# A change to a kernel

A Trainium2 kernel in raw Bass. Each change is traced through the code before it is run; then its result is given, and at the end why.

## The inputs

The reference program's inputs, by name, type and shape:

~~~text
L0_attn_x: float32 [1, 2048, 128]
L0_attn_wq: float32 [128, 128]
L0_attn_w_down: float32 [128, 64]
L0_attn_wk_up: float32 [64, 128]
L0_attn_wv_up: float32 [64, 128]
L0_attn_wo: float32 [128, 128]
L0_ffn_in_proj_w: float32 [384, 128]
L0_ffn_in_proj_b: float32 [384]
L0_ffn_out_proj_w: float32 [128, 128]
L0_ffn_out_proj_b: float32 [128]
L0_ffn_ln1_g: float32 [128]
L0_ffn_ln1_b: float32 [128]
L0_ffn_ln2_g: float32 [128]
L0_ffn_ln2_b: float32 [128]
L0_ffn_wg: float32 [128, 8]
L0_ffn_w1: float32 [8, 128, 512]
L0_ffn_b1: float32 [8, 512]
L0_ffn_w2: float32 [8, 512, 128]
L0_ffn_b2: float32 [8, 128]
~~~

## The kernel

This version passes the check below. Parts that the changes do not touch are left out, as marked.

~~~python
from contextlib import ExitStack
import numpy as np
import concourse.bass as bass
from concourse import mybir
from concourse.alu_op_type import AluOpType as ALU
ACT = mybir.ActivationFunctionType
AX = mybir.AxisListType.X
F32 = mybir.dt.float32
BF16 = mybir.dt.bfloat16
I32 = mybir.dt.int32
P = 128
D = 128
S = 2048
T = S // P
G = 4
GT = T // G
GW = GT * P
E = 8
FF = 512
FC = FF // P
CAP = S // E
H = 16
HD = D // H
NG = 4
GH = H // NG
PAGE = 32
PAGES = S // PAGE
EPS = 1e-5
SCALE = float(HD) ** -0.5
SAFE = 40.0
MASKED = -1e30
Q_PIECE = (2, 0, 0, 0, 1, 1)
K_PIECE = (0, 1, 0, 2, 0, 1)
HALF = P // 2
PAIRS = H // 2
SHIFT_ROW = len(Q_PIECE) * HD
MASK_ROW = SHIFT_ROW + 3
PER_TILE = P // PAGE
USED = MASK_ROW + GT * (PER_TILE - 1)
VW = HD + 1
VC = 32
assert USED <= HALF
def score_units(c):
    whole = [(0, 1), (2, 3)]
    units = []
    for j in range(GT * c):
        units.append([[[(h, j, GW * c, GW, 0)] for h in pair] for pair in whole])
    j, q = GT * c, GW * c
    units.append([[[(h, j, q, 4 * P, 0)] for h in pair] for pair in whole])
    units.append([[[(h, j + 1, q + P, 3 * P, 0), (h, j + 3, q + 3 * P, P, 3 * P)] for h in pair] for pair in whole])
    units.append([[[(h, j + 2, q + 2 * P, 2 * P, 0), (h + 2, j + 2, q + 2 * P, 2 * P, 2 * P)] for h in (0, 1)]])
    return units
BLOCKS = [(c, g) for c in range(G) for g in range(NG)]
GROUPS = [(k, group) for k, (c, _) in enumerate(BLOCKS) for group in score_units(c)]
UNITS = [(k, m, banks) for m, (k, group) in enumerate(GROUPS) for banks in group]
FIRST_UNIT = [min(n for n, unit in enumerate(UNITS) if unit[1] == m) for m in range(len(GROUPS))]
LAST_UNIT = [max(n for n, unit in enumerate(UNITS) if unit[1] == m) for m in range(len(GROUPS))]
LAST_GROUP = [max(m for m, group in enumerate(GROUPS) if group[0] == k) for k in range(len(BLOCKS))]
SLOTS = 3
PB = 8
OB = 2
LAG = 2
TE = GT * E
ORDER = (
# ... lines 65 to 85 left out
def steps(n, engine):
    return [(word[0], int(word[1:])) for word in ORDER[n][engine].split()]
def build(nc, a, out):
    with ExitStack() as ctx:
        def sb(name, shape, dt=F32):
            return ctx.enter_context(nc.sbuf_tensor(name, shape, dt))
        def sem(name):
            return ctx.enter_context(nc.semaphore(name))
        ps = ctx.enter_context(nc.psum_tensor("ps", [P, 8, 512], F32))
# ... lines 95 to 132 left out
        def rows(k):
            return arena[:, S * k:S * (k + 1)].rearrange("p (t d) -> p t d", d=D)
# ... lines 135 to 143 left out
        pexp = arena[:, 6144:14336].rearrange("p (b n) -> p b n", b=PB)
        rope = arena[:, 6144:10240].rearrange("p (b k n) -> p b k n", b=2, k=4)
        square = arena[:, 10240:12288].bitcast(BF16).rearrange("p (w n) -> p w n", w=2 * G)
        shift = arena[0:H, 9216:11264]
# ... lines 148 to 162 left out
        v_st = sb("v_st", [P, T, H, VW])
# ... lines 164 to 176 left out
        piece_dram = nc.dram_tensor("piece_dram", [2, len(Q_PIECE), HD, 2, PAIRS, S], BF16).ap()
        shift_dram = nc.dram_tensor("shift_dram", [H, S], F32).ap()
        row_dram = nc.dram_tensor("row_dram", [H, S], BF16).ap()
        shift3_dram = nc.dram_tensor("shift3_dram", [3, H, S], BF16).ap()
# ... lines 181 to 196 left out
        z_part, x_new = sem("z_part"), sem("x_new")
        proj_mm, rope_part, rotated, high_piece, rest_ready, mid_piece, low_piece = (sem(n) for n in
            ("proj_mm", "rope_part", "rotated", "high_piece", "rest_ready", "mid_piece", "low_piece"))
        v_mm, v_ready, v_ones, piece_out, o_clear = (sem(n) for n in ("v_mm", "v_ready", "v_ones", "piece_out", "o_clear"))
        max_in, max_mm, max_read, top_mm, top_ready, top_out = (sem(n) for n in
            ("max_in", "max_mm", "max_read", "top_mm", "top_ready", "top_out"))
        squared, norm_mm, bound, beyond_mm, flag_ready, true_shift = (sem(n) for n in
            ("squared", "norm_mm", "bound", "beyond_mm", "flag_ready", "true_shift"))
        row_out, shift_in, shift3_out, shift_out = (sem(n) for n in ("row_out", "shift_in", "shift3_out", "shift_out"))
        score_mm, exp_done, pv_done = sem("score_mm"), sem("exp_done"), sem("pv_done")
# ... lines 207 to 211 left out
        CHAIN, BIAS, MISC = 4, 6, 7
        def cols(g):
            return slice(GW * g, GW * (g + 1))
        def bank_tiles(b):
            return ps[:, b, :].rearrange("p (t d) -> p t d", d=D)
        def rows_of(v, n=GT):
            return v.unsqueeze(1).to_broadcast([P, n, D])
        def group(g):
            return slice(GT * g, GT * (g + 1))
        def by_head(w):
            return w.rearrange("p (pair two d) -> p d two pair", two=2, d=HD)
        def by_half(w):
            return w.rearrange("p (d two pair) -> p d two pair", two=2, d=HD)
        def normed_groups(kind):
            return {ROWS: 0, LN2: G - 1}.get(kind, G)
        SMALL, MHA, ROUTE, FOLD = 3, 6, 4, 2
        PACK_DMAS, SHIFT_DMAS = 4, 2
        STORE_DMAS = len(set(Q_PIECE))
        BOUNDS, BOUND_NORMS, BOUND_SHIFT = 7, 2, 5
        @block.sync
        def _(sp):
            def load_x(g):
                sp.dma_start(x_tm[:, group(g), :],
                             a["x"][cols(g), :].rearrange("(t p) d -> p t d", p=P)).then_inc(x_in[g], 16)
# ... lines 236 to 255 left out
            for i, dst in enumerate((cos, sin)):
                sp.dma_start(dst, a["rope"][i]).then_inc(rope_in, 16)
            sp.wait_ge(prep_mm, PREP_MM)
            sp.wait_ge(prep_dve, PREP_DVE)
# ... lines 260 to 263 left out
            def load_packed(from_pairs, pairs, where, done):
                for side in range(2):
                    for half in range(2):
                        src = piece_dram[side, :, :, half, from_pairs, where].rearrange("b d p n -> (b d) p n")
                        sp.dma_start(packed[HALF * half:HALF * half + SHIFT_ROW, side, pairs, where], src).then_inc(done, 16)
            def load_shift_row(g):
                sp.wait_ge(row_out, 16 * (g + 1))
                if g == 0:
                    sp.wait_ge(template_in, 16 * 2 * 2)
                for half in range(2):
                    at = HALF * half + SHIFT_ROW
                    sp.dma_start(packed[at:at + 1, 0, :, cols(g)],
                                 row_dram[PAIRS * half:PAIRS * (half + 1), cols(g)].unsqueeze(0)).then_inc(packed_in[g], 16)
# ... lines 277 to 293 left out
            beyond_safe = sp.value_load(flag[0:1, 0:1], min_val=0, max_val=H)
            with sp.If(beyond_safe > 0):
                for g in range(G):
                    sp.wait_ge(packed_in[g], 16 * (PACK_DMAS + SHIFT_DMAS))
                for half in range(2):
                    at = HALF * half + SHIFT_ROW
                    none = a["template"][0, 0:1].bitcast(BF16).unsqueeze(1).to_broadcast([1, GH // 2, S])
                    sp.dma_start(packed[at:at + 1, 0, 0:GH // 2, :], none).then_inc(max_in, 16)
                sp.sem_inc(top_out, 16)
                with sp.Fori(0, NG) as g:
                    sp.wait_ge(top_mm, g + 1)
                    load_packed(bass.ds(g * (GH // 2), GH // 2), slice(0, GH // 2), slice(0, S), max_in)
                    sp.wait_ge(top_ready, g + 2)
                    dst = shift_dram[bass.ds(g * GH, GH), :].rearrange("h (t p) -> (h t) p", p=P)
                    sp.dma_start(dst, topT[:, :]).then_inc(top_out, 16)
                sp.wait_ge(top_out, 16 + 16 * NG)
                for half in range(2):
                    sp.dma_start(shift[PAIRS * half:PAIRS * (half + 1), :],
                                 shift_dram.rearrange("(p two) n -> two p n", two=2)[half]).then_inc(shift_in, 16)
                sp.wait_ge(top_mm, 1 + NG)
                load_packed(slice(0, GH // 2), slice(0, GH // 2), slice(0, S), max_in)
                sp.wait_ge(max_in, 16 * (SHIFT_DMAS + PACK_DMAS * (NG + 1)))
                sp.wait_ge(true_shift, 4)
                sp.dma_start(shift3_dram.rearrange("k h n -> h k n"), shift3).then_inc(shift3_out, 16)
                sp.wait_ge(shift3_out, 16)
                for half in range(2):
                    at = HALF * half + SHIFT_ROW
                    sp.dma_start(packed[at:at + 3, 0, :, :],
                                 shift3_dram[:, PAIRS * half:PAIRS * (half + 1), :]).then_inc(shift_out, 16)
                sp.wait_ge(shift_out, 16 * 2)
            for g in range(G):
                sp.wait_ge(x_new, 2 * G + g + 1)
                sp.dma_start(out[cols(g), :].rearrange("(t p) d -> p t d", p=P),
                             x_tm[:, GT * g:GT * (g + 1), :]).then_inc(stored, 16)
            sp.wait_ge(stored, 16 * G)
        @block.gpsimd
        def _(pool):
            def ln_rsqrt(kind, n, g):
                t, q, with_offset = group(g), G * n + g, g < normed_groups(kind)
                pool.wait_ge(ln_stats[kind], q + 1)
                pool.tensor_scalar(var_eps[:, t], mv[:, t, 1], EPS, None, ALU.add).then_inc(ln_var[kind], 1)
                if with_offset:
                    pool.tensor_scalar(neg_mean[:, t], mv[:, t, 0], -1.0, None, ALU.mult).then_inc(ln_offset[kind], 1)
                pool.wait_ge(ln_var[kind], q + 1)
                pool.tensor_tensor(rstd[:, t], var_eps[:, t], neg_half[:], ALU.pow).then_inc(ln_rstd[kind], 1)
                if with_offset:
                    pool.wait_ge(ln_rstd[kind], q + 1)
                    pool.wait_ge(ln_offset[kind], 2 * (normed_groups(kind) * n + g) + 1)
                    pool.tensor_tensor(offset[:, t], neg_mean[:, t], rstd[:, t], ALU.mult).then_inc(ln_offset[kind], 1)
            pool.memset(neg_half[:], -0.5).then_inc(prep_pool, 1)
            pool.wait_ge(prep_pool, 1)
            def feed_forward(n):
                for step, g in steps(n, "pool"):
                    if step == "X":
                        ln_rsqrt(ROWS, n, g)
                    elif step == "P":
                        ln_rsqrt(LN1, n, g)
                    elif step == "Z":
                        ln_rsqrt(LN2, n, g)
                    elif step == "F" and n == 0:
                        ln_rsqrt(ATTN, n, g)
                    elif step == "D":
                        pool.wait_ge(const_in, 16 * SMALL)
                        pool.tensor_scalar(lnb[:], lnb[:], 0.5, None, ALU.mult).then_inc(prep_pool, 1)
                        pool.wait_ge(prep_pool, 2)
                    elif step == "B":
                        pool.wait_ge(x_new if n else x_in[g], G + g + 1 if n else 16)
                        pool.tensor_tensor(xb[:, group(g), :], x_tm[:, group(g), :], rows_of(lnb[:, 1, :]),
                                           ALU.add).then_inc(xb_ready, 1)
                    elif step == "E":
                        t, k = g, T * n + g
                        pool.wait_ge(pair_ready, k + 1)
                        if t >= 2:
                            pool.wait_ge(z_ready, k - 1)
                        q = quad[:, t % 2, :]
                        pool.tensor_tensor(q, pair[:, t % 2, 0:2 * D], pair[:, t % 2, 2 * D:4 * D],
                                           ALU.add).then_inc(quad_ready, 1)
                        pool.wait_ge(quad_ready, 2 * k + 1)
                        pool.tensor_tensor(q[:, 0:D], q[:, 0:D], q[:, D:2 * D], ALU.add).then_inc(quad_ready, 1)
                        pool.wait_ge(quad_ready, 2 * k + 2)
                        if t % GT == 0:
                            pool.wait_ge(bias_read, G * n + t // GT + 1)
                        pool.tensor_tensor(y[:, t, :], q[:, 0:D], base[:, t, :], ALU.add).then_inc(z_ready, 1)
            feed_forward(0)
            pool.memset(v_st[:, :, :, HD:VW], 1.0).then_inc(v_ones, 1)
            for w in range(2 * G):
                pool.wait_ge(rope_part, 2 * w + 2)
                if w >= 2:
                    pool.wait_ge(rest_ready, w - 1)
                    pool.wait_ge(squared, w - 1)
                pool.tensor_tensor(rope[:, w % 2, 2, :], rope[:, w % 2, 0, :], rope[:, w % 2, 1, :],
                                   ALU.add).then_inc(rotated, 1)
            feed_forward(1)
        @block.scalar
        def _(act):
            def normalise(kind, n, g, src, dst):
                act.wait_ge(ln_offset[kind], 2 * (normed_groups(kind) * n + g) + 2)
                for t in range(GT * g, GT * (g + 1)):
                    ins = nc.scalar.activation(dst[:, t, :], src[:, t, :], ACT.Identity,
                                               bias=offset[:, t:t + 1], scale=rstd[:, t:t + 1])
                ins.then_inc(normed[kind], 1)
            def copy_turned(kind, n, g, bank, dst):
                act.wait_ge(turned[kind], G * n + g + 1)
                nc.scalar.activation(dst[:, cols(g)], ps[:, bank, :], ACT.Copy).then_inc(copied[kind], 1)
            def feed_forward(n):
                for step, g in steps(n, "act"):
                    q, bank = G * n + g, CHAIN + g % 2
                    if step == "U":
                        copy_turned(OUT, 0, g, g % 2, oT)
                    elif step == "A":
                        copy_turned(ROWS, n, g, bank, xT)
                    elif step == "M":
                        normalise(LN1, n, g, y, y)
                    elif step == "C":
                        act.wait_ge(route_in, 16 * ROUTE)
                        act.wait_ge(turned[Y1], q + 1)
                        nc.scalar.activation(y1T[:, cols(g)], ps[:, bank, :], ACT.Identity,
                                             bias=g1c[:, 1:2], scale=g1c[:, 0:1]).then_inc(copied[Y1], 1)
                    elif step == "L":
                        act.wait_ge(logit_sub, q + 1)
                        nc.scalar.activation(expo[:, group(g), :], logit[:, group(g), :], ACT.Exp).then_inc(exp_ready, 1)
                    elif step == "D":
                        act.wait_ge(prep_mm, 4 + g)
                        nc.scalar.activation(w12[:, 512 * g:512 * (g + 1)], ps[:, g, :], ACT.Copy).then_inc(prep_act, 1)
                    elif step == "K":
                        act.wait_ge(coef_mm, q + 1)
                        nc.scalar.activation(coefT[:, g, :], ps[0:TE, MISC, P * (2 + g % 2):P * (3 + g % 2)],
                                             ACT.Copy).then_inc(coefT_ready, 1)
                    elif step == "B":
                        act.wait_ge(bias_mm, q + 1)
                        nc.scalar.activation(base[:, group(g), :], bank_tiles(BIAS), ACT.Copy).then_inc(bias_read, 1)
                    elif step == "E":
                        t, k = g, T * n + g
                        act.wait_ge(high_mm, k + 1)
                        act.wait_ge(coef_ready, G * n + t // GT + 1)
                        if t >= 2:
                            act.wait_ge(pair_ready, k - 1)
                        for e in range(E // 2, E):
                            cut = slice(D * (e - E // 2), D * (e - E // 2 + 1))
                            ins = nc.scalar.activation(prod[:, t % 2, cut], ps[:, t % 2, cut], ACT.Copy,
                                                       scale=coef[:, t, e:e + 1])
                        ins.then_inc(high_ready, 1)
                    elif step == "V":
                        normalise(LN2, n, g, y, y)
                    elif step == "S":
                        normalise(ATTN, n, g, x_tm, xn)
                    elif step == "T":
                        copy_turned(ATTN, n, g, bank, xT)
            feed_forward(0)
            def take_values(g):
                act.wait_ge(v_mm, g + 1)
                nc.scalar.activation(v_st[:, group(g), :, 0:HD],
                                     ps[:, 4 * (g % 2) + 1, :].rearrange("p (t h d) -> p t h d", h=H, d=HD),
                                     ACT.Copy).then_inc(v_ready, 1)
            for w in range(2 * G + 1):
                if w < 2 * G:
                    act.wait_ge(rotated, w + 1)
                    nc.scalar.activation(piece[:, w % 2, 0, cols(w // 2)], rope[:, w % 2, 2, :],
                                         ACT.Copy).then_inc(high_piece, 1)
                    nc.scalar.activation(square[:, w, :], rope[:, w % 2, 2, :], ACT.Square).then_inc(squared, 1)
                if w >= 1:
                    act.wait_ge(rest_ready, w)
                    nc.scalar.activation(piece[:, (w - 1) % 2, 1, cols((w - 1) // 2)], rope[:, (w - 1) % 2, 3, :],
                                         ACT.Copy).then_inc(mid_piece, 1)
                if w >= 2 and w % 2 == 0:
                    take_values(w // 2 - 1)
            for n in range(len(UNITS)):
                act.wait_ge(score_mm, n + 1)
                if n >= PB:
                    act.wait_ge(pv_done, UNITS[n - PB][1] + 1)
                at = 2 * (n % SLOTS)
                nc.scalar.activation(pexp[:, n % PB, :], ps[:, at:at + 2, :].rearrange("p b n -> p (b n)"), ACT.Exp,
                                     scale=SCALE).then_inc(exp_done, 1)
            feed_forward(1)
        @block.vector
        def _(dve):
            def ln_stats_of(kind, n, g, src):
                for t in range(GT * g, GT * (g + 1)):
                    ins = dve.bn_stats(stats[:, t, :], src[:, t, :])
                ins.then_inc(ln_part[kind], 1)
                dve.wait_ge(ln_part[kind], G * n + g + 1)
                for t in range(GT * g, GT * (g + 1)):
                    ins = dve.bn_aggr(mv[:, t, :], stats[:, t, :])
                ins.then_inc(ln_stats[kind], 1)
            def by_expert(bank_cols, g):
                return ps[:, MISC, bank_cols + TE * g:bank_cols + TE * (g + 1)].rearrange("p (t e) -> p t e", e=E)
            def over_experts(v, g):
                return v[:, group(g)].unsqueeze(2).to_broadcast([P, GT, E])
            def feed_forward(n):
                for step, g in steps(n, "dve"):
                    q, tt = G * n + g, group(g)
                    if step == "O":
                        dve.wait_ge(out_mm, g + 1)
                        dve.tensor_tensor(x_tm[:, tt, :], x_tm[:, tt, :], bank_tiles(2 + g % 2), ALU.add).then_inc(x_new, 1)
                    elif step == "X":
                        dve.wait_ge(x_new if n else x_in[g], G + g + 1 if n else 16)
                        ln_stats_of(ROWS, n, g, x_tm)
                    elif step == "W":
                        dve.wait_ge(mha_in, 16 * MHA)
                        dve.tensor_copy(bv_rep, bv.to_broadcast([P, D])).then_inc(prep_dve, 1)
                        dve.wait_ge(prep_mm, 2)
                        dve.tensor_tensor(w_mha[:], ps[:, BIAS, 0:D], ident[:], ALU.add).then_inc(prep_dve, 1)
                        dve.tensor_tensor(b_mha[:], ps[:, BIAS, D:2 * D], ob_rep, ALU.add).then_inc(prep_dve, 1)
                        dve.wait_ge(prep_mm, 3)
                        dve.tensor_copy(w_mha[:], ps[:, BIAS, 2 * D:3 * D]).then_inc(prep_dve, 1)
                    elif step == "P":
# ... lines 500 to 503 left out
                        for t in range(GT * g, GT * (g + 1)):
                            ins = dve.scalar_tensor_tensor(y[:, t, :], ps[:, CHAIN + g % 2, D * (t % GT):D * (t % GT + 1)],
                                                           rstd[:, t:t + 1], b_mha[:], ALU.mult, ALU.add)
                        ins.then_inc(mha_read, 1)
                        dve.wait_ge(mha_read, q + 1)
# ... lines 509 to 515 left out
                    elif step == "R":
                        if n == 0:
                            dve.wait_ge(route_in, 16 * ROUTE)
                        dve.wait_ge(exp_ready, q + 1)
                        dve.tensor_reduce(row_sum[:, tt], expo[:, tt, :], AX, ALU.add).then_inc(route, 1)
                        dve.scalar_tensor_tensor(ranked[:, tt, :], expo[:, tt, :], 1.0, rank[:, tt, :],
                                                 ALU.is_ge, ALU.mult).then_inc(route, 1)
# ... lines 523 to 534 left out
                                                 ALU.is_le, ALU.mult).then_inc(kept, 1)
                        dve.wait_ge(kept, q + 1)
                        dve.tensor_tensor(coef[:, tt, :], pick[:, tt, :], over_experts(gate, g), ALU.mult).then_inc(coef_ready, 1)
                        dve.wait_ge(coef_ready, q + 1)
                    elif step == "D":
                        dve.wait_ge(fold_in, 16 * FOLD)
                        dve.wait_ge(prep_mm, 6)
                        dve.tensor_tensor(b12_cols, ps[:, 2, 0:E].unsqueeze(1).to_broadcast([P, GT, E]),
                                          b2_t.unsqueeze(1).to_broadcast([P, GT, E]), ALU.add).then_inc(prep_dve, 1)
                    elif step == "H":
                        dve.wait_ge(prep_mm, 7)
                        dve.wait_ge(const_in, 16 * SMALL)
                        dve.tensor_tensor(b12_big[:], ps[0:TE, 2, P:2 * P].unsqueeze(1).to_broadcast([TE, GT, D]),
                                          tile_is[:].unsqueeze(2).to_broadcast([TE, GT, D]), ALU.mult).then_inc(prep_dve, 1)
                        dve.wait_ge(prep_mm, 8)
                        dve.tensor_copy(by_half(wkv[:, 0, :]), by_head(ps[:, 3, 0:D]))
                        dve.tensor_copy(wkv[:, 1, :], ps[:, 3, D:2 * D]).then_inc(prep_dve, 1)
                    elif step == "E":
                        t, k = g, T * n + g
                        dve.wait_ge(low_mm, k + 1)
                        dve.wait_ge(high_ready, k + 1)
                        if t >= 2:
                            dve.wait_ge(quad_ready, 2 * (k - 2) + 1)
                        for e in range(E // 2):
                            ins = dve.scalar_tensor_tensor(pair[:, t % 2, D * e:D * (e + 1)],
                                                           ps[:, 2 + t % 2, D * e:D * (e + 1)], coef[:, t, e:e + 1],
                                                           prod[:, t % 2, D * e:D * (e + 1)], ALU.mult, ALU.add)
                        ins.then_inc(pair_ready, 1)
                    elif step == "Z":
                        dve.wait_ge(z_ready, T * n + GT * (g + 1))
                        ln_stats_of(LN2, n, g, y)
                    elif step == "F":
                        if g < G - 1:
                            dve.wait_ge(normed[LN2], (G - 1) * n + g + 1)
                            dve.tensor_tensor(y[:, tt, :], y[:, tt, :], rows_of(lnb[:, 0, :]), ALU.mult).then_inc(z_part, 1)
                            dve.wait_ge(z_part, q + 1)
                            dve.wait_ge(xb_ready, q + 1)
                            dve.tensor_tensor(x_tm[:, tt, :], y[:, tt, :], xb[:, tt, :], ALU.add).then_inc(x_new, 1)
                        else:
                            dve.wait_ge(ln_stats[LN2], q + 1)
                            for t in range(GT * g, GT * (g + 1)):
                                ins = dve.scalar_tensor_tensor(y[:, t, :], y[:, t, :], mv[:, t, 0:1], lnb[:, 0, :],
                                                               ALU.subtract, ALU.mult)
                            ins.then_inc(z_part, 1)
                            dve.wait_ge(z_part, q + 1)
                            dve.wait_ge(ln_rstd[LN2], q + 1)
                            dve.wait_ge(xb_ready, q + 1)
                            for t in range(GT * g, GT * (g + 1)):
                                ins = dve.scalar_tensor_tensor(x_tm[:, t, :], y[:, t, :], rstd[:, t:t + 1], xb[:, t, :],
                                                               ALU.mult, ALU.add)
                            ins.then_inc(x_new, 1)
                        if n == 0:
                            dve.wait_ge(x_new, g + 1)
                            ln_stats_of(ATTN, n, g, x_tm)
            feed_forward(0)
            dve.wait_ge(att_in, 16 * 5)
            dve.tensor_copy(by_half(wq[:]), by_head(wqo[:, 0, :])).then_inc(prep_dve, 1)
            dve.wait_ge(prep_dve, PREP_DVE + 1)
            for k, w in enumerate((wq[:], wkv[:, 0, :])):
                even_odd = w.rearrange("p (n two head) -> p n two head", two=2, head=H)
                to = wsw[:, k, :].rearrange("p (n two head) -> p n two head", two=2, head=H)
                dve.tensor_scalar(to[:, :, 0, :], even_odd[:, :, 1, :], -1.0, None, ALU.mult).then_inc(prep_dve, 1)
                dve.tensor_copy(to[:, :, 1, :], even_odd[:, :, 0, :]).then_inc(prep_dve, 1)
            dve.wait_ge(rope_in, 16 * 2)
            dve.memset(bound_k[:, 0:1], 0.0)
            dve.memset(worst[:, 0:1], 0.0)
            def bound_rows(g):
                at = BOUNDS * g
                norms = [ps[0:H, 4 * (g % 2) + 2 * side, :] for side in range(2)]
                for side in range(2):
                    dve.wait_ge(norm_mm, 2 * g + side + 1)
                    dve.tensor_reduce(longest[:, side, g:g + 1], norms[side], AX, ALU.max).then_inc(bound, 1)
                dve.wait_ge(bound, at + 2)
                dve.tensor_tensor(bound_k[:, g + 1:g + 2], bound_k[:, g:g + 1], longest[:, 1, g:g + 1], ALU.max).then_inc(bound, 1)
                dve.wait_ge(bound, at + 3)
                dve.tensor_scalar(line[:, g:g + 1], bound_k[:, g + 1:g + 2], -0.51, None, ALU.mult).then_inc(bound, 1)
                dve.wait_ge(bound, at + 4)
                dve.tensor_scalar(shift_row[:, cols(g)], norms[0], -0.51, line[:, g:g + 1], ALU.mult, ALU.add).then_inc(bound, 1)
                dve.tensor_tensor(bound_qk[:, g:g + 1], longest[:, 0, g:g + 1], bound_k[:, g + 1:g + 2], ALU.add).then_inc(bound, 1)
                dve.wait_ge(bound, at + 6)
                dve.tensor_tensor(worst[:, g + 1:g + 2], worst[:, g:g + 1], bound_qk[:, g:g + 1], ALU.max).then_inc(bound, 1)
            for w in range(2 * G + 2):
                if w < 2 * G:
                    g, side = w // 2, w % 2
                    dve.wait_ge(proj_mm, w + 1)
                    if w >= 2:
                        dve.wait_ge(rotated, w - 1)
                    for k, table in enumerate((cos, sin)):
                        dve.tensor_tensor(rope[:, w % 2, k, :], ps[:, 4 * (g % 2) + 2 * side + k, :],
                                          table[:, cols(g)], ALU.mult).then_inc(rope_part, 1)
                if 1 <= w <= 2 * G:
                    v = w - 1
                    dve.wait_ge(high_piece, v + 1)
                    if v >= 2:
                        dve.wait_ge(low_piece, v - 1)
                    dve.tensor_tensor(rope[:, v % 2, 3, :], rope[:, v % 2, 2, :], piece[:, v % 2, 0, cols(v // 2)],
                                      ALU.subtract).then_inc(rest_ready, 1)
                if w >= 2:
                    v = w - 2
                    dve.wait_ge(mid_piece, v + 1)
                    dve.tensor_tensor(piece[:, v % 2, 2, cols(v // 2)], rope[:, v % 2, 3, :],
                                      piece[:, v % 2, 1, cols(v // 2)], ALU.subtract).then_inc(low_piece, 1)
                if w >= 3 and w % 2 == 1:
                    bound_rows((w - 3) // 2)
            dve.wait_ge(bound, BOUNDS * G)
            dve.tensor_scalar(beyond[:, 0:1], worst[:, G:G + 1], 2 * SAFE / SCALE, None, ALU.is_le).then_inc(bound, 1)
            dve.wait_ge(bound, BOUNDS * G + 1)
            dve.tensor_scalar(beyond[:, 1:2], beyond[:, 0:1], -1.0, 1.0, ALU.mult, ALU.add).then_inc(bound, 1)
            dve.wait_ge(beyond_mm, 1)
            dve.tensor_scalar(flag[:], ps[0:1, 0, 0:1], -2.0, None, ALU.mult).then_inc(flag_ready, 1)
            dve.wait_ge(flag_ready, 1)
            beyond_safe = dve.value_load(flag[0:1, 0:1], min_val=0, max_val=H)
            with dve.If(beyond_safe > 0):
                dve.memset(top[:, GH * T:P], 0.0).then_inc(max_read, 2)
                dve.sem_inc(top_ready, 1)
                with dve.Fori(0, NG) as gg:
                    for m in range(GH * T):
                        t = m % T
                        dve.wait_ge(max_mm, gg * (GH * T) + m + 1)
                        flat = ps[:, 4 * (m % 2):4 * (m % 2) + 4, :].rearrange("p b n -> p (b n)")
                        dve.tensor_reduce(top[:, m:m + 1], flat[:, 0:P * (t + 1)], AX, ALU.max).then_inc(max_read, 1)
                    dve.wait_ge(top_mm, gg + 2)
                    dve.wait_ge(top_out, gg * 16 + 16)
                    dve.tensor_scalar(topT[:], ps[0:GH * T, 0, 0:P], -1.0, None, ALU.mult).then_inc(top_ready, 1)
                dve.wait_ge(shift_in, 16 * 2)
                dve.tensor_copy(shift3[:, 0, :], shift).then_inc(true_shift, 1)
                dve.wait_ge(true_shift, 1)
                dve.tensor_tensor(shift_rest, shift, shift3[:, 0, :], ALU.subtract).then_inc(true_shift, 1)
                dve.wait_ge(true_shift, 2)
                dve.tensor_copy(shift3[:, 1, :], shift_rest).then_inc(true_shift, 1)
                dve.wait_ge(true_shift, 3)
                dve.tensor_tensor(shift3[:, 2, :], shift_rest, shift3[:, 1, :], ALU.subtract).then_inc(true_shift, 1)
                dve.wait_ge(true_shift, 4)
            dve.memset(ps[:, 6:8, :], 0.0).then_inc(o_clear, 1)
            for k, (c, g) in enumerate(BLOCKS):
                b = k % OB
                dve.wait_ge(pv_done, LAST_GROUP[k] + 1)
                dve.tensor_copy(o_sb[:, b, :], ps[:, 6 + b, :]).then_inc(o_copied, 1)
                dve.wait_ge(o_turned, k + 1)
                turned_o = ps[:, 6 + b, :].rearrange("p (t h v) -> p t h v", h=GH, v=VC)
                dve.reciprocal(den[:, b, :, :], turned_o[:, :, :, HD]).then_inc(den_ready, 1)
                dve.wait_ge(den_ready, k + 1)
                dst = attn_tm[:, group(c), GH * HD * g:GH * HD * (g + 1)]
                dve.tensor_tensor(dst.rearrange("p t (h d) -> p t h d", d=HD), turned_o[:, :, :, 0:HD],
                                  den[:, b, :, :].unsqueeze(3).to_broadcast([P, GT, GH, HD]),
                                  ALU.mult).then_inc(o_read, 1)
            feed_forward(1)
        @block.tensor
        def _(pe):
            def turn(kind, g, src):
                for k in range(GT):
                    ins = pe.transpose(ps[:, CHAIN + g % 2, P * k:P * (k + 1)], src[:, GT * g + k, :], ident[:])
                ins.then_inc(turned[kind], 1)
            def by_tile(bank, g, lhs, rhs, done):
                for k in range(GT):
                    n = P * (GT * g + k)
                    ins = pe.matmul(ps[:, bank, D * k:D * (k + 1)], lhs[:, n:n + P], rhs, start=True, stop=True)
                ins.then_inc(done, 1)
            misc_read = {"L": logit_sub, "R": kept, "K": coefT_ready}
            misc_steps = [(step, G * n + g) for n in range(2) for step, g in steps(n, "pe") if step in misc_read]
            def misc_free(step, q):
                at = misc_steps.index((step, q))
                if at:
                    last, of = misc_steps[at - 1]
                    pe.wait_ge(misc_read[last], of + 1)
            def feed_forward(n):
                for step, g in steps(n, "pe"):
                    q, bank = G * n + g, CHAIN + g % 2
                    if step in misc_read:
                        misc_free(step, q)
                    if step == "W":
                        pe.wait_ge(mha_in, 16 * MHA)
                        pe.matmul(ps[:, BIAS, 0:D], wv, woT, start=True, stop=True).then_inc(prep_mm, 1)
                        pe.wait_ge(prep_dve, 1)
                        pe.matmul(ps[:, BIAS, D:2 * D], bv_rep, woT, start=True, stop=True).then_inc(prep_mm, 1)
                        pe.wait_ge(prep_dve, 3)
# ... lines 711 to 816 left out
            def project(g):
                pe.wait_ge(copied[ATTN], g + 1 if g == 0 else G)
                if g >= 2:
                    pe.wait_ge(bound, BOUNDS * (g - 2) + BOUND_SHIFT)
                    pe.wait_ge(v_ready, g - 1)
                    pe.wait_ge(rope_part, 4 * (g - 2) + 4)
                for side in range(2):
                    for k, lhs in enumerate(((wq[:], wsw[:, 0, :]), (wkv[:, 0, :], wsw[:, 1, :]))[side]):
                        ins = pe.matmul(ps[:, 4 * (g % 2) + 2 * side + k, :], lhs, xT[:, cols(g)], start=True, stop=True)
                    ins.then_inc(proj_mm, 1)
            def norms_and_values(g):
                for side in range(2):
                    pe.wait_ge(squared, 2 * g + side + 1)
                    pe.wait_ge(rope_part, 4 * g + 2 * side + 2)
                    pe.matmul(ps[0:H, 4 * (g % 2) + 2 * side, :], head_of[:], square[:, 2 * g + side, :],
                              start=True, stop=True).then_inc(norm_mm, 1)
                by_tile(4 * (g % 2) + 1, g, xT, wkv[:, 1, :], v_mm)
            for g in range(G + 1):
                if g < G:
                    project(g)
                if g >= 1:
                    norms_and_values(g - 1)
            pe.wait_ge(v_ready, G)
            pe.wait_ge(bound, BOUNDS * G + 2)
            pe.matmul(ps[0:1, 0, 0:1], beyond[:, 1:2], neg_half[0:H, 0:1], start=True, stop=True).then_inc(beyond_mm, 1)
            pe.wait_ge(flag_ready, 1)
            beyond_safe = pe.value_load(flag[0:1, 0:1], min_val=0, max_val=H)
            with pe.If(beyond_safe > 0):
                pe.sem_inc(top_mm, 1)
                with pe.Fori(0, NG) as gg:
                    pe.wait_ge(max_in, gg * (16 * PACK_DMAS) + 16 * (SHIFT_DMAS + PACK_DMAS))
                    pe.wait_ge(top_ready, gg + 1)
                    for m in range(GH * T):
                        h, t = m // T, m % T
                        pe.wait_ge(max_read, gg * (GH * T) + m + 1)
                        rows = slice(HALF * (h % 2), HALF * (h % 2) + SHIFT_ROW)
                        masked = slice(HALF * (h % 2), HALF * (h % 2) + USED)
                        for n in range(0, P * t, 512):
                            w = min(512, P * t - n)
                            pe.matmul(ps[:, 4 * (m % 2) + n // 512, 0:w], packed[rows, 0, h // 2, P * t:P * (t + 1)],
                                      packed[rows, 1, h // 2, n:n + w], start=True, stop=True,
                                      tile_position=(HALF * (h % 2), 0))
                        ins = pe.matmul(ps[:, 4 * (m % 2) + t // GT, P * (t % GT):P * (t % GT + 1)],
                                        packed[masked, 0, h // 2, P * t:P * (t + 1)],
                                        packed[masked, 1, h // 2, P * t:P * (t + 1)], start=True, stop=True,
                                        tile_position=(HALF * (h % 2), 0))
                        ins.then_inc(max_mm, 1)
                    pe.wait_ge(max_read, gg * (GH * T) + GH * T + 2)
                    pe.transpose(ps[:, 0, 0:P], top[:], ident[:]).then_inc(top_mm, 1)
                pe.wait_ge(top_ready, 1 + NG)
                pe.wait_ge(shift_out, 16 * 2)
            def scores(n):
                k, _, banks = UNITS[n]
                c, g = BLOCKS[k]
                if n == 0 or UNITS[n - 1][0] != k and g == 0:
                    pe.wait_ge(packed_in[c], 16 * (PACK_DMAS + SHIFT_DMAS))
                if n >= SLOTS:
                    pe.wait_ge(exp_done, n - SLOTS + 1)
                for i in range(len(banks[0])):
                    for b in range(2):
                        h, j, q, w, col = banks[b][i]
                        rows = slice(HALF * b, HALF * b + (USED if j >= GT * c else MASK_ROW))
                        pair = (GH * g + h) // 2
                        ins = pe.matmul(ps[:, 2 * (n % SLOTS) + b, col:col + w], packed[rows, 1, pair, P * j:P * (j + 1)],
                                        packed[rows, 0, pair, q:q + w], start=True, stop=True,
                                        tile_position=(HALF * b, 0))
                ins.then_inc(score_mm, 1)
            def values(m):
                k, group_units = GROUPS[m]
                c, g = BLOCKS[k]
                first = m == 0 or GROUPS[m - 1][0] != k
                pe.wait_ge(exp_done, LAST_UNIT[m] + 1)
                if first and k >= OB:
                    pe.wait_ge(o_read, k - OB + 1)
                pieces = [(FIRST_UNIT[m] + u, b, block) for u, banks in enumerate(group_units)
                          for b in range(2) for block in banks[b]]
                for n, b, (h, j, q, w, col) in sorted(pieces, key=lambda x: (x[2][1], x[2][0])):
                    ins = pe.matmul(ps[32 * h:32 * h + VW, 6 + k % OB, q - GW * c:q - GW * c + w],
                                    v_st[:, j, GH * g + h, :], pexp[:, n % PB, 512 * b + col:512 * b + col + w],
                                    start=(j == 0), stop=(j == GT * c + 2), tile_position=(0, 32 * h), skip_group_check=True)
                ins.then_inc(pv_done, 1)
            def turn_output(k):
                pe.wait_ge(o_copied, k + 1)
                for j in range(GT):
                    ins = pe.transpose(ps[:, 6 + k % OB, P * j:P * (j + 1)], o_sb[:, k % OB, P * j:P * (j + 1)], ident[:])
                ins.then_inc(o_turned, 1)
            pe.wait_ge(o_clear, 1)
            turning = {min(LAST_GROUP[k] + LAG, len(GROUPS) - 1): k for k in range(len(BLOCKS))}
            done = 0
            for m in range(len(GROUPS)):
                while done < min(LAST_UNIT[m] + SLOTS, len(UNITS)):
                    scores(done)
                    done += 1
                values(m)
                if m in turning:
                    turn_output(turning[m])
            pe.wait_ge(o_read, len(BLOCKS))
            feed_forward(1)
PREP_MM, PREP_DVE = 8, 7
def bf16_bits(x):
    return (x.astype(np.float32).view(np.uint32) >> 16).astype(np.uint16)
def constants():
    inv = 1.0 / 10000.0 ** (np.arange(0, HD, 2, dtype=np.float32) / HD)
    ang = np.outer(np.arange(S, dtype=np.float32), inv)
    rope = np.stack([np.cos(ang), np.sin(ang)]).astype(np.float32)
    rope = np.repeat(rope.transpose(0, 2, 1), 2 * H, axis=1)
    te = np.arange(P)
    tile, page = np.arange(S) // P % GT, np.arange(S) % P // PAGE
    q_side = np.zeros((USED - SHIFT_ROW, S))
    k_side = np.zeros((USED - SHIFT_ROW, S))
    k_side[0:3] = 1
    for i in range(GT):
        for r in range(1, PER_TILE):
            at = MASK_ROW - SHIFT_ROW + i * (PER_TILE - 1) + r - 1
            q_side[at] = (tile == i) & (page < r)
            k_side[at] = np.where((tile == i) & (page == r), MASKED, 0.0)
    return {
        "ident": np.eye(P, dtype=np.float32),
        "centre": (np.eye(P) - 1.0 / D).astype(np.float32),
        "tri": bf16_bits(np.stack([np.triu(np.ones((P, P))), np.ones((P, P))], axis=1)),
        "tile_is": (te[:TE, None] // E == np.arange(GT)[None, :]).astype(np.float32),
        "rank": np.tile(E - np.arange(E, dtype=np.float32), T),
        "head_of": bf16_bits(te[:, None] % H == np.arange(H)[None, :]),
        "rope": rope,
        "template": bf16_bits(np.stack([q_side, k_side])),
    }
def kernel(**inputs):
    import concourse.bacc as _bacc
    from concourse.bass_utils import run_bass_kernel_spmd as _run
    v = {k: np.asarray(x) for k, x in inputs.items()}
    arrays = {
        "x": v["L0_attn_x"].reshape(S, D),
        "wv": v["L0_ffn_in_proj_w"][2 * D:3 * D], "bv": v["L0_ffn_in_proj_b"][2 * D:3 * D].reshape(D, 1),
        "woT": v["L0_ffn_out_proj_w"].T, "ob": v["L0_ffn_out_proj_b"],
        "g1c": np.stack([v["L0_ffn_ln1_g"], v["L0_ffn_ln1_b"]], axis=1),
        "lnb": np.stack([v["L0_ffn_ln2_g"], v["L0_ffn_ln2_b"]]),
        "wg": v["L0_ffn_wg"], "w1T": v["L0_ffn_w1"].transpose(0, 2, 1), "w2": v["L0_ffn_w2"],
        "b1_t": v["L0_ffn_b1"].reshape(E, P, FC).transpose(1, 2, 0), "b2_t": v["L0_ffn_b2"].T,
        "wq": v["L0_attn_wq"], "wo": v["L0_attn_wo"], "w_downT": v["L0_attn_w_down"].T,
        "wk_up": v["L0_attn_wk_up"], "wv_up": v["L0_attn_wv_up"],
    }
    arrays.update(constants())
    arrays = {k: np.ascontiguousarray(x) for k, x in arrays.items()}
    nc = _bacc.Bacc("TRN2", target_bir_lowering=False, num_devices=1)
    a = {k: nc.dram_tensor(f"in_{k}", x.shape, mybir.dt.from_np(x.dtype), kind="ExternalInput").ap()
         for k, x in arrays.items()}
    out = nc.dram_tensor("out_rows", (S, D), F32, kind="ExternalOutput").ap()
    build(nc, a, out)
    r = _run(nc, [{f"in_{k}": x for k, x in arrays.items()}], core_ids=[0])
    return r.results[0]["out_rows"].reshape(1, S, D)
~~~

## The check

Each version is built for the chip and then run in the instruction-level simulator with its race detector on. The run must end, and the outputs must be finite and agree with the reference within bounds. A version can fail by a data race, a semaphore race, a deadlock, NaN or inf, wrong values, a read of memory that it has not written, or a refusal by the build. The simulator fills memory that was never written with NaN and refuses most reads of bytes that still belong to an earlier tile.

## Change 1, to the kernel above

~~~diff
--- before.py
+++ after.py
@@ -376,13 +376,6 @@
                         pool.tensor_tensor(y[:, t, :], q[:, 0:D], base[:, t, :], ALU.add).then_inc(z_ready, 1)
             feed_forward(0)
             pool.memset(v_st[:, :, :, HD:VW], 1.0).then_inc(v_ones, 1)
-            for w in range(2 * G):
-                pool.wait_ge(rope_part, 2 * w + 2)
-                if w >= 2:
-                    pool.wait_ge(rest_ready, w - 1)
-                    pool.wait_ge(squared, w - 1)
-                pool.tensor_tensor(rope[:, w % 2, 2, :], rope[:, w % 2, 0, :], rope[:, w % 2, 1, :],
-                                   ALU.add).then_inc(rotated, 1)
             feed_forward(1)
         @block.scalar
         def _(act):
@@ -617,11 +610,15 @@
                 if w < 2 * G:
                     g, side = w // 2, w % 2
                     dve.wait_ge(proj_mm, w + 1)
-                    if w >= 2:
-                        dve.wait_ge(rotated, w - 1)
                     for k, table in enumerate((cos, sin)):
                         dve.tensor_tensor(rope[:, w % 2, k, :], ps[:, 4 * (g % 2) + 2 * side + k, :],
                                           table[:, cols(g)], ALU.mult).then_inc(rope_part, 1)
+                    dve.wait_ge(rope_part, 2 * w + 2)
+                    if w >= 2:
+                        dve.wait_ge(rest_ready, w - 1)
+                        dve.wait_ge(squared, w - 1)
+                    dve.tensor_tensor(rope[:, w % 2, 2, :], rope[:, w % 2, 0, :], rope[:, w % 2, 1, :],
+                                      ALU.add).then_inc(rotated, 1)
                 if 1 <= w <= 2 * G:
                     v = w - 1
                     dve.wait_ge(high_piece, v + 1)
@@ -901,6 +898,7 @@
                     ins = pe.transpose(ps[:, 6 + k % OB, P * j:P * (j + 1)], o_sb[:, k % OB, P * j:P * (j + 1)], ident[:])
                 ins.then_inc(o_turned, 1)
             pe.wait_ge(o_clear, 1)
+            pe.wait_ge(v_ones, 1)
             turning = {min(LAST_GROUP[k] + LAG, len(GROUPS) - 1): k for k in range(len(BLOCKS))}
             done = 0
             for m in range(len(GROUPS)):
~~~

### Trace

1. The hunks in order.
 - Pool: the eight-trip loop that adds `rope[:, w % 2, 0, :]` and `rope[:, w % 2, 1, :]` into `rope[:, w % 2, 2, :]` goes, with its waits on `rope_part`, `rest_ready` and `squared` and its increments of `rotated`. The `v_st` ones memset (`v_ones`) is now followed directly by `feed_forward(1)`.
 - DVE: `wait_ge(rotated, w - 1)` goes. After the two products come a wait `rope_part >= 2w+2`, for w >= 2 waits `rest_ready >= w-1` and `squared >= w-1`, and the add with `rotated`.
 - PE: `pe.wait_ge(v_ones, 1)` is added before the score and value loop.

2. Legality of the moved add. Its operands are float32 SBUF views of `arena`, [128, 512], all from partition 0. The DVE hang described in the Trainium skill's VectorE page needs two SBUF inputs starting in different quadrants; here both start in quadrant 0. No space changes.

3. Does the add read its inputs fresh? The same skill page says that the DRAIN does not make a same-engine read-after-write safe. The products increment `rope_part` once each, so after trip w the total is 2w+2: 2 at w=0, 8 at w=3, 16 at w=7. Only the DVE increments it, and the wait asks for exactly that total. Both products have landed.

4. Can products of trip w overwrite slots that the add of w-2 still reads, with the `rotated` wait gone? For w=2, the slot is 0 and the earlier add is w=0. In DVE trip 1, v=0 and `dve.wait_ge(high_piece, 1)` is executed. ACT raises `high_piece` to 1 only after `act.wait_ge(rotated, 1)`, which is the completion of add 0. For w=7, trip 6 waits `high_piece >= 6`, which follows `rotated >= 6`, the completion of add 5. The replacement order holds for every w >= 2.

5. Can add w overwrite component 2 while old readers remain? The readers of add w-2's result are ACT's high copy, ACT's square and the DVE subtract. The subtract is covered by `rest_ready >= w-1`, the square by `squared >= w-1`, and the high copy by `high_piece >= w-1` in trip w-1. At w=2 these are 1, 1, 1; at w=7 they are 6, 6, 6.

6. Fresh reads of component 2. ACT waits `rotated >= w+1`. The DVE subtract for v=w-1 waits `high_piece >= v+1`, which follows `rotated >= v+1`. At w=8, v=7 needs `high_piece` 8, after `rotated` 8. The total of `rotated` stays 8, from one engine.

7. Does the DVE block on something that it would itself produce later?
 - w=0, 1: `proj_mm` 1 and 2 come from `project(0)`, and no squared wait applies.
 - w=2: `rest_ready >= 1` was issued in trip 1; `squared >= 1` needs only ACT trip 0. `proj_mm` 3 needs `project(1)`, whose `copied[ATTN] >= 4` follows from `feed_forward(0)` on the other engines; the DVE has already finished its share.
 - w=4: `proj_mm` 5 needs `project(2)`: `bound >= 5` from `bound_rows(0)` in trip 3, `v_ready >= 1`, `rope_part >= 4`. ACT trip 2 takes values 0 after `rotated` 3 and `rest_ready` 2, both from DVE trip 2. `v_mm` 1 needs `squared` 2 and `rope_part` 4, already reachable.
 - w=5: the add waits `squared >= 4`, from ACT trip 3, which follows the value take in trip 2. That is satisfied without trip 5.
 - w=7: `squared >= 6` is ACT trip 5, behind `take_values(1)` in trip 4. `v_mm` 2 comes after `project(2)` and `squared` 4, `rope_part` 8. None needs DVE trip 7. `project(3)` needs `bound >= 12`, given in trip 5, and `v_ready >= 2`, from ACT trip 4.
 No cycle appears.

8. The arena. Slot 0 of `rope` covers columns 6144:8192 and component 2 covers 7168:7680; slot 1's component 2 covers 9216:9728. Might an old Pool use of those bytes now be loose? The mapping of rows is left out. The printed Pool accesses to row data in `feed_forward(0)` are E and B. The DVE waits `z_ready >= 16` at the last Z and `xb_ready >= 4` at the last F, so it has seen them end before trip 0. The steps of `feed_forward` are partly left out, but the printed dependencies close these accesses.

9. ACT writes `square` at 10240:12288 after `rotated`. That increment now comes from the DVE, which has the knowledge in step 8, so ACT inherits it. Later `pexp` writes follow ACT's own wait on `rotated` 8 and the score chain. `shift` at 9216:11264 is loaded by sync after DVE and PE signals that come after trip 9.

10. Does Pool now run `feed_forward(1)` too early? Statistics steps wait `ln_stats` counts for n=1, B waits `x_new >= 4+g+1` from the DVE's O step, and E waits `pair_ready >= 17` and up. All are raised in the DVE's second `feed_forward`, behind attention. The prescaling D belongs to the hidden ORDER; its position relative to the removed loop changes only if it lies in n=1, and nothing printed shows it there.

11. The ones column. The memset writes element 8 of each nine; `values` reads `v_st[:, j, head, :]`, all nine. The removed adds once came between the memset and `rotated`, giving PE an indirect order. Is it lost? `pe.wait_ge(v_ones, 1)` stands before every `values(m)`, and its single increment comes from the memset. Pool reaches the memset after `feed_forward(0)` without needing PE's attention work, so this cannot hang.

12. ACT's `take_values` writes elements 0:8 while the memset may still write element 8; these are now unordered. With 4-byte elements and stride 9, the byte sets are disjoint: 0:32 against 32:36 of each 36 bytes. No byte is shared.

13. Another indirect use of Pool's progress is `neg_half`, read by PE at `beyond_mm`. Pool waits `prep_pool >= 1` before any `ln_rsqrt`, and PE's `copied[ATTN]` descends from those through ACT's `normalise`. That order survives.

14. Weighing. The arithmetic and its operands are unchanged, every removed wait has a counterpart, and no cycle is found. The riskiest new access is the product write of trip w over add w-2's inputs, closed by `dve.wait_ge(high_piece, v + 1)` in trip w-1; the ones column is closed by the new `v_ones` wait. The remaining doubt lies in unseen arena aliases and in the interleaved `v_st` writes. The forecast is a pass.

Verdict before the run: it passes the check (chance of passing: 88 in 100).

### Result

The version passed the check. It also gave the right result on a Trainium2 chip.

## Why change 1 passed

A near version failed with a data race:

~~~text
RaceCondition: Single-core race (core 0)
READ(v_st) without proper synchronization with prior op WRITE(v_st) which is Pool instruction #114, but this READ is only synchronized with Pool instructions through #113.
Prior Instruction I-497 :  PL Memset out=[dt.float32@v_st_set+8:[[2304, 128], [9, 256]]] mode=Const constant=1065353216  update:S[v_ones]++1
Current Instruction I-4194 :  PE Matmult wait:S[exp_done]>=2 out=[dt.float32@ps_set+3072:[[4096, 9], [1, 512]]] in=[dt.float32@arena_set+6144:[[14336, 128], [1, 512]], dt.float32@v_st_set:[[2304, 128], [1, 9]]] start_tensor_calc=True stop_tensor_calc=False tile_size=(128, 32) tile_position=(0, 0) 
~~~

From that version to this one:

~~~diff
--- before.py
+++ after.py
@@ -899,4 +899,5 @@
                 ins.then_inc(o_turned, 1)
             pe.wait_ge(o_clear, 1)
+            pe.wait_ge(v_ones, 1)
             turning = {min(LAST_GROUP[k] + LAG, len(GROUPS) - 1): k for k in range(len(BLOCKS))}
             done = 0
~~~

The easiest break was the ones column of `v_st`. In the kernel before the change, Pool ran `pool.memset(v_st[:, :, :, HD:VW], 1.0)` and then the adds that raised `rotated`. ACT waited on `rotated`, and PE on ACT, so PE's value matmuls were ordered behind the memset without naming it.

With the adds on the DVE, `rotated` says nothing about that memset. The near version lacks only `pe.wait_ge(v_ones, 1)`, and its message names the pair: the `Pool instruction #114` memset, which updates `S[v_ones]++1`, and a PE matmul waiting only `S[exp_done]>=2`, synchronised with Pool `through #113`. The added wait stands before the first `values(m)`, and `v_ones` has one increment.

The DVE side holds too. The add waits `rope_part` at 2w+2 for its inputs, and `rest_ready` and `squared` at w-1 before overwriting component 2. The dropped `rotated` wait is covered by `dve.wait_ge(high_piece, v + 1)` in trip w-1, since ACT raises `high_piece` after `rotated`. The deciding rule, that a read must have proper synchronization with another engine's prior write, comes from the message. The Trainium skill's GPSIMD page also requires the semaphore between dependent instructions on different engines.

The trace in hindsight. Step 11 decided it: it found the order formerly carried by Pool's adds and `rotated`, and closed it with the new wait, exactly the near version's fault. Step 14 ranked the product write as riskiest and the ones column second; the near run shows that the column's only order was the new wait. Step 8 rests on the left-out arena mapping, and steps 8 and 10 on partly left-out `feed_forward` and ORDER lines. The simulator pass settles the arena doubt and the interleaved `v_st` writes of step 12 for its race detector; on the chip, a right result was seen.

To carry over. When work moves off an engine's queue, list what that engine wrote before the moved instructions, and check that each reader of those bytes still reaches the write through some wait once the moved semaphore comes from another engine.
